# A change to a kernel

A Trainium2 kernel in raw Bass. Each change is traced through the code before it is run; then its result is given, and at the end why.

## The inputs

From the reference program:

~~~python
kernel_name = 'mk_gnn_ffn_d1_gnn_r8_b2bea6'
~~~

The reference program's inputs, by name, type and shape:

~~~text
x: float32 [1250, 512]
src: int32 [20000]
dst: int32 [20000]
edge_attr_64: float32 [20000, 64]
L0_gnn_W1: float32 [1088, 512]
L0_gnn_b1: float32 [512]
L0_gnn_W2: float32 [512, 512]
L0_gnn_b2: float32 [512]
L0_gnn_W3: float32 [1024, 512]
L0_gnn_b3: float32 [512]
L0_gnn_W4: float32 [512, 512]
L0_gnn_b4: float32 [512]
L0_gnn_gamma: float32 [512]
L0_gnn_beta: float32 [512]
L0_ffn_gate_weight: float32 [16, 512]
L0_ffn_w1: float32 [16, 256, 512]
L0_ffn_w2: float32 [16, 512, 256]
~~~

## The kernel

This version passes the check below. Parts that the changes do not touch are left out, as marked.

~~~python
from contextlib import ExitStack
import concourse.bass as bass
from concourse import mybir
F32 = mybir.dt.float32
F32R = mybir.dt.float32r
I32 = mybir.dt.int32
ALU = mybir.AluOpType
ACT = mybir.ActivationFunctionType
AX_X = mybir.AxisListType.X
NODES, HID, EDGES, EDIM = 1250, 512, 20000, 64
EXPERTS, FFN = 16, 256
P = 128
NB = 125
NE = NB + 1
BLOCKS = NODES // NB
KC = HID // P
# ... lines 17 to 26 left out
ROUTE_TILES = (TOP_K * NODES + EXPERTS * (P - 1)) // P
# ... lines 28 to 40 left out
def f32(ap):
    return ap.bitcast(F32)
def need(eng, sem, n):
    if not isinstance(n, int) or n > 0:
        eng.wait_ge(sem, n)
def item(i, c, slots=2, unroll=None):
    unroll = unroll or slots
    return i * unroll + c, c % slots, i * (unroll // slots) + c // slots
def within(n, count):
    return not isinstance(n, int) or 0 <= n < count
def steps(eng, step, first, last, lo, hi, unroll=2):
    for s in range(first, lo):
        step(0, s)
    with eng.Fori(0, (hi - lo + 1) // unroll) as i:
        for a in range(unroll):
            step(i, lo + a)
    for s in range(hi + 1, last + 1):
        step(0, s)
def gnn_ffn_kernel(nc, x, src, dst, edge_attr, W1, b1, W2, b2, W3, b3, W4, b4, gamma, beta, gate_w, w1, w2, out):
    top = ExitStack()
    with top:
# ... lines 62 to 69 left out
        def sb(name, shape, dt, ctx=top):
            return ctx.enter_context(nc.sbuf_tensor(name, shape, dt))
        ident = sb("ident", [P, P], F32)
        ones = sb("ones", [P, P], F32)
# ... lines 74 to 102 left out
def prologue(nc, T):
    x, src, dst, edge_attr = T["x"], T["src"], T["dst"], T["edge_attr"]
    W1, W2 = T["W1"], T["W2"]
    ident, ones, minus_r, plus_r, bias_r = T["ident"], T["ones"], T["minus_r"], T["plus_r"], T["bias_r"]
# ... lines 107 to 109 left out
    w1_raw, w1h, w1l = T["w_raw"], T["w1h"], T["w1l"]
# ... lines 111 to 113 left out
    with ctx:
        def sb(name, shape, dt):
            return ctx.enter_context(nc.sbuf_tensor(name, shape, dt))
        def pb(name, shape, dt=F32):
# ... lines 118 to 126 left out
        w2_raw = x_raw[:, 0:KC, :]
# ... lines 128 to 161 left out
        ps_t = pb("ps_t", [P, 2, 512])
        ps_a = pb("ps_a", [P, 2, 512])
        ps_b = pb("ps_b", [P, 2, 512])
        ps_m = pb("ps_m", [P, 512])
# ... lines 166 to 168 left out
        S = {n: sem(n) for n in names}
# ... lines 170 to 179 left out
        def _(sp):
# ... lines 181 to 183 left out
            for k in range(0, 2 * KC, KC):
                sp.dma_start(w1_raw[:, k:k + KC, :], W1[k * P:(k + KC) * P, :].rearrange("(k p) n -> p k n", p=P)).then_inc(w1_in[k // KC], 16)
# ... lines 186 to 193 left out
            sp.dma_start(w2_raw, W2.rearrange("(k p) n -> p k n", p=P)).then_inc(S["w2_in"], 16)
            def step(i, c):
                t, k, _ = item(i, c - 1)
                if within(t, BLOCKS):
                    sp.wait_ge(S["a_out"], t + 1)
                    sp.dma_start(src_rows[bass.ds(t, 1)].rearrange("a p d -> (a p) d"), tabs[:, k, 0, :]).then_inc(a_stored[k], 16)
                    sp.wait_ge(S["b_out"], t + 1)
                    sp.dma_start(dst_rows[bass.ds(t, 1)].rearrange("a p d -> (a p) d"), tabs[:, k, 1, :]).then_inc(b_stored[k], 16)
# ... lines 202 to 206 left out
        def _(pool):
# ... lines 208 to 227 left out
            for k in range(KC + KC // 2, 2 * KC):
                pool.wait_ge(S["w1_hi"], k + 1)
                nc.gpsimd.tensor_tensor(w1l[:, k, :], w1_raw[:, k, :], f32(w1h[:, k, :]), ALU.subtract).then_inc(S["w1_dst_lo"], 1)
# ... lines 231 to 233 left out
            def grouped():
# ... lines 235 to 243 left out
                with pool.If(unsorted > 0):
                    pool.wait_ge(S["pos_ready"], 1)
                    ea_cols = edge_attr.rearrange("(p j) d -> j p d", p=EP)
                    with pool.Fori(0, EJ) as j:
                        pool.dma_start(ea_row[:], ea_cols[bass.ds(j, 1)].rearrange("a p d -> (a p) d")).then_inc(S["scat_in"], 16)
                        nc.gpsimd.tensor_copy(rec_row[:], rec_i[:, bass.ds(j, 1), :].rearrange("p a r -> p (a r)")).then_inc(S["row_ready"], 1)
                        nc.gpsimd.tensor_copy(pos_row[:], pos_i[:, bass.ds(j, 1)]).then_inc(S["row_ready"], 1)
# ... lines 251 to 262 left out
            def step(i, c):
                t, k, _ = item(i, c)
                if within(t, BLOCKS) and not first_tiles(t):
                    pool.wait_ge(S["xn_ready"], t + 1)
                    need(pool, S["xt_tr"], t - 1)
                    nc.gpsimd.tensor_copy(xn_op[0:NB, k, :], xn_all[:, bass.ds(t, 1), :].rearrange("p a d -> p (a d)")).then_inc(S["op_ready"], 1)
# ... lines 269 to 283 left out
        def _(act):
            for n, b in enumerate(("b1", "b2", "b3", "b4")):
                act.dma_start(bias_raw[:, n, :], T[b].rearrange("(a n) -> a n", a=1).to_broadcast([2, HID])).then_inc(S["bias_in"], 16)
# ... lines 287 to 291 left out
            nc.scalar.activation(rs[:, 1, :], rs[:, 0, :], ACT.Exp, scale=-0.5).then_inc(S["rstd_ready"], 1)
            def w1_hi(half):
                act.wait_ge(w1_in[half], 16)
                for k in range(half * KC, (half + 1) * KC):
                    nc.scalar.activation(w1h[:, k, :], w1_raw[:, k, :], ACT.Copy).then_inc(S["w1_hi"], 1)
            w1_hi(0)
            def step(i, c):
                t, k, _ = item(i, c)
                if within(t, BLOCKS):
                    act.wait_ge(S["xt_tr"], t + 1)
                    need(act, S["b_ready"], t - 1)
                    nc.scalar.activation(xTh[:, k, :], ps_t[:, k, 0:KC * NE], ACT.Copy).then_inc(S["xT_hi"], 1)
                if isinstance(i, int) and c == 0:
                    act.wait_ge(S["bias_in"], 64)
                    nc.scalar.activation(bias_hi[:, 0, :], bias_raw[:, 0, :], ACT.Copy).then_inc(S["bias_hi_ready"], 1)
                    w1_hi(1)
                if isinstance(i, int) and c == 1:
                    nc.scalar.activation(bias_hi[:, 1:, :], bias_raw[:, 1:, :], ACT.Copy).then_inc(S["bias_hi_ready"], 1)
                t, k, used = item(i, c - 1)
                if within(t, BLOCKS):
                    act.wait_ge(S["a_ready"], t + 1)
                    need(act, a_stored[k], used * 16)
                    nc.scalar.activation(tabs[:, k, 0, :], ps_a[0:NB, k, :], ACT.Copy).then_inc(S["a_out"], 1)
                if isinstance(i, int) and c == 3:
                    act.wait_ge(S["w2_in"], 16)
                    nc.scalar.activation(W2h[:], w2_raw, ACT.Copy).then_inc(S["edge_hi"], 1)
                    act.wait_ge(S["wc_in"], 32)
                    nc.scalar.activation(Wch[:], wc_raw[:], ACT.Copy).then_inc(S["edge_hi"], 1)
            steps(act, step, 0, BLOCKS, 4, BLOCKS - 1)
        @block.vector
        def _(dve):
# ... lines 323 to 336 left out
            def normalised(first, end):
                for t in range(first, end):
                    nc.vector.tensor_scalar(xn_all[:, t, :], x_raw[0:NB, t, :], mv[:, t, 0:1], rs[:, 2, t:t + 1], ALU.subtract, ALU.mult).then_inc(S["xn_ready"], 1)
            normalised(0, 2)
            dve.wait_ge(S["const"], 1)
            for t in range(2):
                nc.vector.tensor_scalar(xn_op[0:NB, t, :], x_raw[0:NB, t, :], mv[:, t, 0:1], rs[:, 2, t:t + 1], ALU.subtract, ALU.mult).then_inc(S["op_ready"], 1)
            c.inc(nc.vector.tensor_copy(plus_r[:], ones[0:2, :]))
            c.inc(nc.vector.tensor_scalar(minus_r[:], ones[0:2, :], -1.0, None, ALU.mult))
            for k in range(KC):
                dve.wait_ge(S["w1_hi"], k + 1)
                nc.vector.tensor_tensor(w1l[:, k, :], w1_raw[:, k, :], f32(w1h[:, k, :]), ALU.subtract).then_inc(S["w1_lo"], 1)
            def bias_rows(first, end, ready):
# ... lines 350 to 353 left out
                nc.vector.scalar_tensor_tensor(out=bias_r[:, first:end, :], in0=hi, scalar=row_is1[0:2, 0:1], in1=raw,
                                               op0=ALU.mult, op1=ALU.add).then_inc(S["bias_ready"], 1)
# ... lines 356 to 395 left out
            def places():
                unsorted = dve.value_load(flag_i[0:1, 0:1], min_val=0, max_val=EDGES)
                with dve.If(unsorted > 0):
# ... lines 399 to 403 left out
                    nc.vector.tensor_tensor(rank[:, 0:BLOCKS, :], rank[:, 1:BLOCKS + 1, :], rank[:, 0:BLOCKS, :], ALU.subtract).then_inc(S["rank_step"], 1)
                    nc.vector.tensor_tensor(below[:, 0:BLOCKS, :], below[:, 1:BLOCKS + 1, :], below[:, 0:BLOCKS, :], ALU.subtract).then_inc(S["rank_step"], 1)
# ... lines 406 to 410 left out
                    nc.vector.tensor_tensor(rank[:, 0:BLOCKS, :], rank[:, 0:BLOCKS, :], below[:, 0:BLOCKS, :], ALU.mult).then_inc(S["rank_step"], 1)
# ... lines 412 to 415 left out
            def step(i, c):
                t, k, _ = item(i, c)
                if within(t, BLOCKS):
                    dve.wait_ge(S["xT_hi"], t + 1)
                    nc.vector.tensor_tensor(xTl[:, k, :], ps_t[:, k, 0:KC * NE], f32(xTh[:, k, :]), ALU.subtract).then_inc(S["xT_lo"], 1)
                if isinstance(i, int) and c == 0:
                    bias_rows(0, 1, 1)
                    for w in range(KC, KC + KC // 2):
                        dve.wait_ge(S["w1_hi"], w + 1)
                        nc.vector.tensor_tensor(w1l[:, w, :], w1_raw[:, w, :], f32(w1h[:, w, :]), ALU.subtract).then_inc(S["w1_dst_lo"], 1)
# ... lines 426 to 432 left out
                t, k, used = item(i, c - 1)
# ... lines 434 to 447 left out
        def _(pe):
            pe.wait_ge(S["const"], 1)
            def step(i, c):
# ... lines 451 to 476 left out
                if isinstance(i, int) and c == 2:
                    pe.wait_ge(S["cnt_ready"], 1)
                    nc.tensor.matmul(ps_m[:, 0:BLOCKS + 2], ones[0:EP, :], row_cnt[:], start=True, stop=True)
                    nc.tensor.matmul(ps_m[0:EP, 64:64 + BLOCKS + 2], tri[:], row_cnt[:], start=True, stop=True).then_inc(S["cnt_sum"], 1)
# ... lines 481 to 483 left out
def edge_phase(nc, T):
# ... lines 485 to 490 left out
    with ctx:
        def sb(name, shape, dt=F32):
# ... lines 493 to 519 left out
        S = {n: sem("e_" + n) for n in names}
# ... lines 521 to 531 left out
        def _(sp):
            def step(i, c):
                q, k, used = pair(i, c + 4)
                if within(q, PAIRS):
# ... lines 536 to 538 left out
                    for j in range(2):
                        first = sp.value_load(start_i[0:1, bass.ds(q * 2 + j, 1)], min_val=0, max_val=EDGES)
                        sp.dma_start(idx_sl[:, k, j, :], idx_scr[bass.ds(first, P), :]).then_inc(idx_in[k], 16)
                        sp.dma_start(ea_sl[:, k, j, :], ea_scr[bass.ds(first, P), :]).then_inc(ea_in[k], 16)
# ... lines 543 to 547 left out
        def _(pool):
# ... lines 549 to 554 left out
            def step(i, c):
                b, kb, b_used = pair(i, c + 2)
                g, kg, used = pair(i, c + 3)
                def source_rows():
                    pool.wait_ge(idx_in[kg], used * 32 + 32)
                    need(pool, S["pre_ready"], g - 1)
                    carry(g, 0, S["src_free"])
                    for j in range(2):
                        pool.indirect_dma_start(out=gath[:, kg, j, :], out_offset=None, in_=src_table[:, :],
                                                in_offset=bass.IndirectOffsetOnAxis(ap=idx_sl[:, kg, j, 0:1], axis=0)).then_inc(src_gath[kg], 16)
# ... lines 565 to 574 left out
                if within(b, PAIRS):
# ... lines 576 to 580 left out
                    nc.gpsimd.tensor_tensor(ea_hl[:, kb, :, EDIM:2 * EDIM], ea_sl[:, kb], f32(ea_hl[:, kb, :, 0:EDIM]), ALU.subtract).then_inc(S["split"], 1)
# ... lines 582 to 584 left out
                if within(q, PAIRS):
                    pool.wait_ge(S["msg_hi_ready"], q + 1)
                    need(pool, S["sum_ps"], q - 1)
                    nc.gpsimd.tensor_tensor(msg_lo[:, k], act2[:, k], f32(msg_hi[:, k]), ALU.subtract).then_inc(S["msg_lo_ready"], 1)
                for w in of_step(pool_parts, i, c):
                    pool.wait_ge(S["w3_hi"], hi_order.index(w) + 1)
                    nc.gpsimd.tensor_tensor(w3l[:, w, :], w_raw[:, w, :], f32(w3h[:, w, :]), ALU.subtract).then_inc(S["w3_lo"], 1)
            steps(pool, step, FIRST, LAST, LO, HI, UNROLL)
        @block.scalar
        def _(act):
            nc.scalar.preload_act_table_set(EXP_LN_SET)
            def step(i, c):
# ... lines 597 to 600 left out
                if second:
                    act.wait_ge(S["lin2_ps"], q2 + 1)
                    need(act, S["msg_lo_ready"], q2 - 1)
                    nc.scalar.activation(act2[:, k2], ps_2[:, k2], ACT.Exp, scale=-1.0).then_inc(S["exp2"], 1)
                r, kr, _ = pair(i, c - 1)
                if within(r, PAIRS):
                    act.wait_ge(S["hT_ps"], r + 1)
                    need(act, S["lin2_ps"], r - 1)
                    nc.scalar.activation(hTh[:, kr], ps_h[:], ACT.Copy).then_inc(S["hT_hi"], 1)
# ... lines 610 to 615 left out
                if first:
                    act.wait_ge(S["sq1"], q + 1)
                    nc.scalar.activation(act1[:, k], act1[:, k], ACT.Ln, bias=half_col[:], scale=0.5).then_inc(S["ln1"], 1)
                if second:
                    act.wait_ge(S["sq2"], q2 + 1)
                    nc.scalar.activation(act2[:, k2], act2[:, k2], ACT.Ln, bias=half_col[:], scale=0.5).then_inc(S["ln2"], 1)
                if first:
                    act.wait_ge(S["ln1"], q + 1)
                    nc.scalar.activation(act1[:, k], act1[:, k], ACT.Exp, scale=-1.0).then_inc(S["quot1"], 1)
# ... lines 625 to 629 left out
                if second:
                    act.wait_ge(S["ln2"], q2 + 1)
                    nc.scalar.activation(act2[:, k2], act2[:, k2], ACT.Exp, scale=-1.0).then_inc(S["quot2"], 1)
                for w in of_step(act_parts, i, c):
                    act.wait_ge(S["w3_in"], 16)
                    nc.scalar.activation(w3h[:, w, :], w_raw[:, w, :], ACT.Copy).then_inc(S["w3_hi"], 1)
            steps(act, step, FIRST, LAST, LO, HI, UNROLL)
        @block.vector
        def _(dve):
            def lo_parts(i, c):
                for w in of_step(dve_parts, i, c):
                    dve.wait_ge(S["w3_hi"], hi_order.index(w) + 1)
                    nc.vector.tensor_tensor(w3l[:, w, :], w_raw[:, w, :], f32(w3h[:, w, :]), ALU.subtract).then_inc(S["w3_lo"], 1)
            def step(i, c):
# ... lines 644 to 646 left out
                n, kn, used = pair(i, c + 1)
# ... lines 648 to 654 left out
                if within(g, PAIRS):
                    dve.wait_ge(S["quot2"], g + 1)
                    nc.vector.scalar_tensor_tensor(out=act2[:, kg], in0=act2[:, kg], scalar=1.0, in1=ps_2[:, kg],
                                                   op0=ALU.subtract, op1=ALU.mult).then_inc(S["msg_ready"], 1)
# ... lines 659 to 667 left out
                if within(n, PAIRS):
                    dve.wait_ge(S["lin1_ps"], n + 1)
                    dve.wait_ge(both_gath[kn], used * 32 + 32)
# ... lines 671 to 673 left out
                if within(a, PAIRS):
                    rows = []
                    for j in range(2):
                        b = dve.value_load(block_i[0:1, bass.ds(a * 2 + j, 1)], min_val=0, max_val=BLOCKS - 1)
                        rows.append(agg[:, bass.ds(b, 1), :].rearrange("p a d -> p (a d)"))
                r, kr, _ = pair(i, c - 1)
                if within(r, PAIRS):
                    dve.wait_ge(S["hT_hi"], r + 1)
                    nc.vector.tensor_tensor(hTl[:, kr], ps_h[:], f32(hTh[:, kr]), ALU.subtract).then_inc(S["hT_lo"], 1)
                for j in range(2):
# ... lines 684 to 687 left out
                    if within(g, PAIRS):
                        dve.wait_ge(S["dst_ready"], g + 1)
                        nc.vector.tensor_scalar(onehot[:, kg, j, :], iota_n[:], dloc[:, bass.ds(g * 2 + j, 1)], None, ALU.is_equal).then_inc(S["onehot_ready"], 1)
                if first:
                    dve.wait_ge(S["quot1"], q + 1)
                    nc.vector.scalar_tensor_tensor(out=act1[:, k], in0=act1[:, k], scalar=1.0, in1=pre[:, k],
                                                   op0=ALU.subtract, op1=ALU.mult).then_inc(S["h_ready"], 1)
                l, kl, lused = pair(i, c + 2)
                if within(l, PAIRS):
                    dve.wait_ge(idx_in[kl], lused * 32 + 32)
                    nc.vector.tensor_tensor(dloc[:, bass.ds(l * 2, 2)], idx_sl[:, kl, :, 2], block_off[:, bass.ds(l * 2, 2)], ALU.subtract).then_inc(S["dst_ready"], 1)
# ... lines 699 to 701 left out
            steps(dve, step, FIRST, LAST, LO, HI, UNROLL)
        @block.tensor
        def _(pe):
            def step(i, c):
# ... lines 706 to 708 left out
                def lin2(j, d, part, weights, last=False):
                    return nc.tensor.matmul(ps_2[:, kr, j, :], part[:, kr, j, d * P:(d + 1) * P], weights[:, d, :], start=False, stop=last)
                if within(n, PAIRS):
                    pe.wait_ge(S["split"], n + 1)
# ... lines 713 to 756 left out
            steps(pe, step, FIRST, LAST, LO, HI, UNROLL)
# ... lines 758 to 760 left out
def node_phase(nc, T):
# ... lines 762 to 765 left out
    E = EXPERTS
    KK = 2 * KC
    ctx = ExitStack()
    with ctx:
        def sb(name, shape, dt=F32):
            return ctx.enter_context(nc.sbuf_tensor(name, shape, dt))
        def pb(name, shape):
            return ctx.enter_context(nc.psum_tensor(name, shape, F32))
# ... lines 774 to 800 left out
        names = ("cat_zeroed u_zeroed first_op w4_in w4_hi w4_lo gb_in zeroed op_ready cat_ps cat_hi cat_lo lin_ps bounded exp sq ln quot "
                 "u_ready uT_ps uT_hi uT_lo out_ps y_ready xb_ready x1_ready y_stats y_scaled x1_stats post_y post_x var_y rstd_y var_x rstd_x xl_ready x1_done xlT_ps xlT_hi xlT_lo gate_in gateT_ps gate_hi gate_lo lg_ps lg_out").split()
        S = {n: sem(n) for n in names}
# ... lines 804 to 810 left out
        def _(sp):
            sp.dma_start(gate[:], T["gate_w"]).then_inc(S["gate_in"], 16)
            sp.dma_start(w_raw[:, 0:KC, :], T["W4"].rearrange("(k p) n -> p k n", p=P)).then_inc(S["w4_in"], 16)
            sp.dma_start(gamma_b[:], T["gamma"].rearrange("(a n) -> a n", a=1).to_broadcast([NB, HID])).then_inc(S["gb_in"], 16)
            sp.dma_start(beta_b[:], T["beta"].rearrange("(a n) -> a n", a=1).to_broadcast([NB, HID])).then_inc(S["gb_in"], 16)
            x_rows = T["x"].rearrange("(i p) d -> i p d", p=NB)
            xl_rows = xl_scr.rearrange("(i p) d -> i p d", p=NB)
            def step(i, c):
                z, kz, _ = item(i, c - 3)
                if within(z, BLOCKS):
                    sp.wait_ge(S["xl_ready"], z + 1)
                    sp.dma_start(xl_rows[bass.ds(z, 1)].rearrange("a p d -> (a p) d"), xl_op[0:NB, kz, :]).then_inc(xl_stored[kz], 16)
                t, k, _ = item(i, c + 1)
                if within(t, BLOCKS):
                    need(sp, S["x1_done"], t - 1)
                    sp.dma_start(x_sl[:, k, :], x_rows[bass.ds(t, 1)].rearrange("a p d -> (a p) d")).then_inc(x_in[k], 16)
            steps(sp, step, FIRST, LAST, LO, HI)
# ... lines 828 to 830 left out
        def _(pool):
# ... lines 832 to 834 left out
            def step(i, c):
                t, k, _ = item(i, c + 1)
                if within(t, BLOCKS) and not first_tile(t):
                    need(pool, S["cat_ps"], t - 1)
                    nc.gpsimd.tensor_copy(cat_op[0:NB, k, 0:HID], xn_all[:, bass.ds(t, 1), :].rearrange("p a d -> p (a d)"))
                    nc.gpsimd.tensor_copy(cat_op[0:NB, k, HID:2 * HID], agg[:, bass.ds(t, 1), :].rearrange("p a d -> p (a d)")).then_inc(S["op_ready"], 1)
                p, kp, used = item(i, c - 1)
                if within(p, BLOCKS):
                    pool.wait_ge(S["gb_in"], 32)
                    pool.wait_ge(x_in[kp], used * 16 + 16)
                    nc.gpsimd.tensor_tensor(x_sl[:, kp, :], x_sl[:, kp, :], beta_b[:], ALU.add).then_inc(S["xb_ready"], 1)
            steps(pool, step, FIRST, LAST, LO, HI)
        @block.scalar
        def _(act):
            nc.scalar.preload_act_table_set(EXP_LN_SET)
            act.wait_ge(S["cat_zeroed"], 1)
            nc.scalar.activation(cat_op[0:NB, 0, 0:HID], xn_all[:, 0, :], ACT.Copy).then_inc(S["first_op"], 1)
            act.wait_ge(S["gateT_ps"], 1)
            nc.scalar.activation(gateT[:, :, 0, :], ps_x[:, 0:KC * E].rearrange("p (q e) -> p q e", e=E), ACT.Copy).then_inc(S["gate_hi"], 1)
            def rstd(n, t, var, ready):
# ... lines 855 to 857 left out
                nc.scalar.activation(rs[:, n, 1:2], rs[:, n, 0:1], ACT.Exp, scale=-0.5).then_inc(S[ready], 1)
            def step(i, c):
                p, kp, _ = item(i, c - 2)
                if within(p, BLOCKS):
                    rstd(0, p, "var_y", "rstd_y")
                v, kv, _ = item(i, c - 1)
                if within(v, BLOCKS):
                    act.wait_ge(S["uT_ps"], v + 1)
                    need(act, S["out_ps"], v - 1)
                    nc.scalar.activation(uTh[:, kv, :], ps_v[:, 0:KC * NE], ACT.Copy).then_inc(S["uT_hi"], 1)
                t, k, _ = item(i, c)
                n, kn, _ = item(i, c + 1)
                if within(n, BLOCKS):
                    act.wait_ge(S["cat_ps"], n + 1)
                    need(act, S["lin_ps"], n - 1)
                    nc.scalar.activation(catTh[:, kn, :].rearrange("p (a n) -> p a n", a=2), ps_c[:, :, 0:KC * NE], ACT.Copy).then_inc(S["cat_hi"], 1)
                if first_tile(n):
                    act.wait_ge(S["w4_in"], 16)
                    for q in range(KC):
                        nc.scalar.activation(w4h[:, q, :], w_raw[:, q, :], ACT.Copy).then_inc(S["w4_hi"], 1)
# ... lines 878 to 883 left out
                z, _, _ = item(i, c - 4)
                if within(z, BLOCKS):
                    act.wait_ge(S["xlT_ps"], z + 1)
                    need(act, S["lg_ps"], z)
                    nc.scalar.activation(xlTh[:], ps_x[:, 0:KC * NE], ACT.Copy).then_inc(S["xlT_hi"], 1)
                if within(t, BLOCKS):
                    act.wait_ge(S["sq"], t + 1)
                    nc.scalar.activation(u[0:NB, k, :], u[0:NB, k, :], ACT.Ln, bias=half_col[0:NB, :], scale=0.5).then_inc(S["ln"], 1)
                    act.wait_ge(S["ln"], t + 1)
                    nc.scalar.activation(u[0:NB, k, :], u[0:NB, k, :], ACT.Exp, scale=-1.0).then_inc(S["quot"], 1)
                if within(p, BLOCKS):
                    act.wait_ge(S["x1_ready"], p + 1)
                    nc.scalar.activation(x1_all[:, bass.ds(p, 1), :].rearrange("p a d -> p (a d)"), y[:, kp, :], ACT.Copy).then_inc(S["x1_done"], 1)
                    rstd(1, p, "var_x", "rstd_x")
            steps(act, step, FIRST, LAST, LO, HI)
        @block.vector
        def _(dve):
# ... lines 901 to 904 left out
            nc.vector.tensor_tensor(gateT[:, :, 1, :], ps_x[:, 0:KC * E].rearrange("p (q e) -> p q e", e=E), f32(gateT[:, :, 0, :]), ALU.subtract).then_inc(S["gate_lo"], 1)
# ... lines 906 to 910 left out
            def step(i, c):
# ... lines 912 to 914 left out
                def newton(n, t, ready, name):
                    dve.wait_ge(S[ready], t * 2 + 2)
                    link(name, t * NEWTON + 1, nc.vector.tensor_tensor(rs[:, n, 2:3], rs[:, n, 1:2], rs[:, n, 1:2], ALU.mult))
                    link(name, t * NEWTON + 2, nc.vector.scalar_tensor_tensor(out=rs[:, n, 3:4], in0=mv[:, n, 1:2], scalar=EPS, in1=rs[:, n, 2:3],
                                                                              op0=ALU.add, op1=ALU.mult))
                    link(name, t * NEWTON + 3, nc.vector.tensor_scalar(rs[:, n, 4:5], rs[:, n, 3:4], -0.5, 1.5, ALU.mult, ALU.add))
                    link(name, t * NEWTON + 4, nc.vector.tensor_tensor(rs[:, n, 2:3], rs[:, n, 1:2], rs[:, n, 4:5], ALU.mult))
                def xl_lo():
                    w, _, _ = item(i, c - 4)
                    if within(w, BLOCKS):
                        dve.wait_ge(S["xlT_hi"], w + 1)
                        nc.vector.tensor_tensor(xlTl[:], ps_x[:, 0:KC * NE], f32(xlTh[:]), ALU.subtract).then_inc(S["xlT_lo"], 1)
                p, kp, _ = item(i, c - 2)
                yk = y[:, kp, :]
                if within(p, BLOCKS):
                    dve.wait_ge(S["out_ps"], p + 1)
                    nc.vector.tensor_tensor(yk, xn_all[:, bass.ds(p, 1), :].rearrange("p a d -> p (a d)"), ps_o[0:NB, kp, :], ALU.subtract).then_inc(S["y_ready"], 1)
# ... lines 932 to 936 left out
                z, kz, zused = item(i, c - 3)
                if within(z, BLOCKS):
# ... lines 939 to 941 left out
                    nc.vector.tensor_scalar(xl_op[0:NB, kz, :], y[:, kz, :], mv[:, 1, 0:1], rs[:, 1, 2:3], ALU.subtract, ALU.mult).then_inc(S["xl_ready"], 1)
                if within(p, BLOCKS):
                    dve.wait_ge(S["var_y"], p + 1)
                    nc.vector.scalar_tensor_tensor(out=yk, in0=yk, scalar=mv[:, 0, 0:1], in1=gamma_b[:], op0=ALU.subtract, op1=ALU.mult).then_inc(S["y_scaled"], 1)
                v, kv, _ = item(i, c - 1)
                if within(v, BLOCKS):
                    dve.wait_ge(S["uT_hi"], v + 1)
                    nc.vector.tensor_tensor(uTl[:, kv, :], ps_v[:, 0:KC * NE], f32(uTh[:, kv, :]), ALU.subtract).then_inc(S["uT_lo"], 1)
                l, _, _ = item(i, c - 5)
                if within(l, BLOCKS):
                    dve.wait_ge(S["lg_ps"], l + 1)
                    nc.vector.tensor_copy(lg[:, bass.ds(l, 1), :].rearrange("p a e -> p (a e)"), ps_x[0:NB, 0:2 * E]).then_inc(S["lg_out"], 1)
                n, kn, _ = item(i, c + 1)
                if within(n, BLOCKS):
                    dve.wait_ge(S["cat_hi"], n + 1)
                    nc.vector.tensor_tensor(catTl[:, kn, :].rearrange("p (a n) -> p a n", a=2), ps_c[:, :, 0:KC * NE],
                                            f32(catTh[:, kn, :]).rearrange("p (a n) -> p a n", a=2), ALU.subtract).then_inc(S["cat_lo"], 1)
                t, k, _ = item(i, c)
                if first_tile(n):
                    for q in range(KC):
                        dve.wait_ge(S["w4_hi"], q + 1)
                        nc.vector.tensor_tensor(w4l[:, q, :], w_raw[:, q, :], f32(w4h[:, q, :]), ALU.subtract).then_inc(S["w4_lo"], 1)
# ... lines 964 to 969 left out
                if within(p, BLOCKS):
# ... lines 971 to 973 left out
                    nc.vector.scalar_tensor_tensor(out=yk, in0=yk, scalar=rs[:, 0, 2:3], in1=x_sl[:, kp, :], op0=ALU.mult, op1=ALU.add).then_inc(S["x1_ready"], 1)
# ... lines 975 to 982 left out
                if within(t, BLOCKS):
                    dve.wait_ge(S["quot"], t + 1)
                    nc.vector.scalar_tensor_tensor(out=u[0:NB, k, :], in0=u[0:NB, k, :], scalar=1.0, in1=ps_u[0:NB, k, :],
                                                   op0=ALU.subtract, op1=ALU.mult).then_inc(S["u_ready"], 1)
            steps(dve, step, FIRST, LAST, LO, HI)
        @block.tensor
        def _(pe):
# ... lines 990 to 994 left out
            def step(i, c):
                t, k, _ = item(i, c)
# ... lines 997 to 1009 left out
                v, kv, _ = item(i, c - 1)
# ... lines 1011 to 1016 left out
                n, kn, _ = item(i, c + 1)
# ... lines 1018 to 1026 left out
                l, _, _ = item(i, c - 5)
# ... lines 1028 to 1036 left out
                z, kz, _ = item(i, c - 4)
# ... lines 1038 to 1055 left out
            steps(pe, step, FIRST, LAST, LO, HI)
def ffn_phase(nc, T):
    ident, ones, tri, lg = T["ident"], T["ones"], T["tri"], T["lg"]
    x1_all, xl_scr, route_scr, out = T["x1_all"], T["xl_scr"], T["route_scr"], T["out"]
    E, FC, RT = EXPERTS, FFN // P, ROUTE_TILES
    WS = 4
    GB = 512 // NB
    ctx = ExitStack()
    with ctx:
        def sb(name, shape, dt=F32):
            return ctx.enter_context(nc.sbuf_tensor(name, shape, dt))
        def pb(name, shape):
            return ctx.enter_context(nc.psum_tensor(name, shape, F32))
        def sem(name):
            return ctx.enter_context(nc.semaphore("f_" + name))
        w1Th = sb("w1Th", [P, E, KC, FFN], F32R)
        w1Tl = sb("w1Tl", [P, E, KC, FFN], F32R)
# ... lines 1073 to 1094 left out
        empty = sb("empty", [RT, P], I32)
        iota_r = sb("iota_r", [P, RT])
        reach = sb("reach", [P, RT, E])
        expert_f = sb("expert_f", [P, RT])
        expert_i = sb("expert_i", [P, RT], I32)
        route_i = sb("route_i", [RT, P], I32)
        route_f = sb("route_f", [RT, P])
        valid = sb("valid", [P, RT])
        row_i = sb("row_i", [P, RT], I32)
        gwT = sb("gwT", [E, NODES])
        w_raw = sb("f_w_raw", [P, WS, FC * HID])
        w1_raw = w_raw[:].rearrange("p s (c d) -> p s c d", c=FC)
        w2_raw = w_raw[:].rearrange("p s (q f) -> p s q f", q=KC)
        carrier = sb("f_carrier", [1, 2])
        row_sl = sb("row_sl", [P, 2, 1], I32)
        xg = sb("xg", [P, 2, HID])
        xgTh = sb("xgTh", [P, 2, HID], F32R)
        xgTl = sb("xgTl", [P, 2, HID], F32R)
        hs = sb("hs", [P, 2, FFN])
        hsum = sb("hsum", [P, FC, E])
        hm = sb("hm", [P, FC, E])
        spread_hm = sb("spread_hm", [P, 2, FC, P])
# ... lines 1117 to 1123 stand in the diff
        ps_b = pb("f_ps_b", [P, 512])
# ... lines 1125 to 1131 stand in the diff
        block = ctx.enter_context(nc.Block())
        FIRST, LAST, LO, HI, UNROLL = -3, RT + 2, 4, RT - 4, 4
        def tile(i, c):
            return item(i, c, unroll=UNROLL)
        def bank(k, f):
            return (ps_t, ps_s)[k % 2][:, f, :]
        def flat(ap):
            return ap.rearrange("p a b -> p (a b)")
        @block.sync
        def _(sp):
            w1_rows = T["w1"].rearrange("e (c p) d -> e p c d", p=P)
            w2_rows = T["w2"].rearrange("e (q p) f -> e p q f", p=P)
            def load_w1(i, c):
                e, k, _ = item(i, c, WS)
                need(sp, S["w1T_ps"], (e - (WS - 1)) * FC)
                sp.dma_start(w1_raw[:, k], w1_rows[bass.ds(e, 1)].rearrange("a p c d -> (a p) c d")).then_inc(w1_in[k], 16)
            steps(sp, load_w1, 0, E - 1, WS, E - 1, WS)
            def load_w2(i, c):
# ... lines 1150 to 1156 stand in the diff
                sp.wait_ge(S["res_done"], t + 1)
                sp.dma_start(out[t * NB:(t + 1) * NB, :], x1_all[:, t, :]).then_inc(S["res_out"], 16)
            sp.wait_ge(S["res_out"], 16 * BLOCKS)
        @block.gpsimd
        def _(pool):
            nc.gpsimd.iota(order[:], [[-1, E]], base=E, channel_multiplier=0, allow_small_or_imprecise_dtypes=True).then_inc(S["const"], 1)
            nc.gpsimd.iota(token1[:], [[NB, BLOCKS]], base=1, channel_multiplier=1).then_inc(S["const"], 1)
            nc.gpsimd.iota(iota_r[:], [[1, RT]], base=0, channel_multiplier=0, allow_small_or_imprecise_dtypes=True).then_inc(S["const"], 1)
            nc.gpsimd.memset(empty[:], 0).then_inc(S["const"], 1)
            nc.gpsimd.memset(hsum[:], 0.0).then_inc(S["const"], 1)
            pool.wait_ge(S["const"], 5)
            pool.dma_start(route_scr.rearrange("(t p) a -> t (p a)", p=P), empty[:]).then_inc(S["empty_out"], 16)
            pool.wait_ge(S["empty_out"], 16)
            pool.wait_ge(S["pos_ready"], 1)
            for s in range(TOP_K):
                for b in range(BLOCKS):
                    pool.indirect_dma_start(out=route_scr[:, :], out_offset=bass.IndirectOffsetOnAxis(ap=pos_i[:, s, b:b + 1], axis=0),
                                            in_=token1[:, b:b + 1], in_offset=None).then_inc(S["scattered"], 16)
            pool.wait_ge(S["scattered"], 16 * TOP_K * BLOCKS)
            pool.dma_start(route_i[:], route_scr.rearrange("(t p) a -> t (p a)", p=P)).then_inc(S["route_in"], 16)
            def step(i, c):
                g, k, _ = tile(i, c + 2)
                if within(g, RT):
                    pool.wait_ge(S["row_ready"], g + 1)
                    need(pool, S["xgT_ps"], g - 1)
                    pool.wait_ge(S["carried"], g + 1)
                    nc.gpsimd.tensor_tensor(carrier[:, 0:1], carrier[:, 1:2], carrier[:, 1:2], ALU.add).then_inc(S["carried"], 1)
                    pool.indirect_dma_start(out=xg[:, k, :], out_offset=None, in_=xl_scr[:, :],
# ... lines 1185 to 1190 stand in the diff
                e, e_slot, _ = item(i, c, WS)
                for f in range(FC):
                    act.wait_ge(S["w1T_ps"], e * FC + (f + 1))
                    nc.scalar.activation(w1Th[:, bass.ds(e, 1), :, f * P:(f + 1) * P].rearrange("p a q f -> p (a q) f"),
                                         bank(e_slot, f).rearrange("p (q f) -> p q f", q=KC), ACT.Copy).then_inc(S["w1T_hi"], 1)
            def softmax_exp():
                act.wait_ge(S["diff"], 1)
                nc.scalar.activation(wt[:, 1, :], wt[:, 0, :], ACT.Exp).then_inc(S["exp_out"], 1)
            steps(act, hi_w1, 0, E - 1, 4, E - 1, 4)
            softmax_exp()
            act.wait_ge(S["gw_ps"], 1)
            for n, ps in enumerate((ps_n[0:E, 0, :], ps_n[0:E, 1, :], ps_b[0:E, :])):
                cols = slice(n * GB * NB, min((n + 1) * GB, BLOCKS) * NB)
                nc.scalar.activation(gwT[:, cols], ps[:, 0:cols.stop - cols.start], ACT.Copy).then_inc(S["gw_out"], 1)
            def step(i, c):
                n, kn, _ = tile(i, c + 1)
                if within(n, RT):
                    act.wait_ge(S["xgT_ps"], n + 1)
                    need(act, S["h_ps"], n - 1)
                    nc.scalar.activation(xgTh[:, kn, :], ps_t[:, kn, :], ACT.Copy).then_inc(S["xgT_hi"], 1)
                t, k, _ = tile(i, c)
                if within(t, RT):
                    act.wait_ge(S["h_ps"], t + 1)
                    need(act, S["sum_ps"], t - 1)
                    nc.scalar.activation(hs[:, k, :], ps_n[:, k, 0:FFN], ACT.Silu).then_inc(S["h_act"], 1)
            steps(act, step, FIRST, LAST, LO, HI, UNROLL)
            def diagonal(i, c):
                e, k, _ = item(i, c, WS)
                need(act, S["mean_ps"], e - 1)
                for f in range(FC):
                    ins = nc.scalar.activation(spread_hm[:, k % 2, f, :], ident[:], ACT.Copy, scale=hm[:, f, bass.ds(e, 1)])
# ... lines 1222 to 1229 stand in the diff
            def spread(ap):
                return ap.unsqueeze(2).to_broadcast([NB, BLOCKS, E])
            orders = order[:].unsqueeze(1).to_broadcast([NB, BLOCKS, E])
            dve.wait_ge(S["const"], 5)
            def largest(src, n, hot):
                c.step(nc.vector.tensor_reduce(out=best[:, n, :], in_=src, axis=AX_X, op=ALU.max))
                c.step(nc.vector.tensor_tensor(rank_a[:], src, spread(best[:, n, :]), ALU.is_equal))
                c.step(nc.vector.tensor_tensor(rank_a[:], rank_a[:], orders, ALU.mult))
                c.step(nc.vector.tensor_reduce(out=best[:, 2 + n, :], in_=rank_a[:], axis=AX_X, op=ALU.max))
                c.step(nc.vector.tensor_tensor(hot, orders, spread(best[:, 2 + n, :]), ALU.is_equal))
            c.step(nc.vector.tensor_tensor(logit[:], lg[:, :, 0:E], lg[:, :, E:2 * E], ALU.add))
            largest(logit[:], 0, hot1[:])
            c.step(nc.vector.scalar_tensor_tensor(out=flat(rank_b[:]), in0=flat(hot1[:]), scalar=-1e30, in1=flat(logit[:]), op0=ALU.mult, op1=ALU.add))
            largest(rank_b[:], 1, hot2[:])
            nc.vector.tensor_tensor(wt[:, 0, :], best[:, 1, :], best[:, 0, :], ALU.subtract).then_inc(S["diff"], 1)
# ... lines 1245 to 1247 left out
            c.inc(nc.vector.tensor_tensor_scan(out=flat(seen[:]), data0=ones[0:NB, 0:1].to_broadcast([NB, E * BLOCKS]), data1=flat(mask[:]), initial=0.0,
                                               op0=ALU.mult, op1=ALU.add))
            c.inc(nc.vector.tensor_tensor_scan(out=mscan[:], data0=ones[0:NB, 0:E], data1=msum[:], initial=0.0, op0=ALU.mult, op1=ALU.add))
            dve.wait_ge(S["cnt_ps"], 1)
            c.step(nc.vector.tensor_copy(cnt[:], ps_m[:, 0:E]))
# ... lines 1253 to 1255 left out
            c.step(nc.vector.tensor_tensor_scan(out=tend[:], data0=ones[:, 0:E], data1=ntile[:], initial=0.0, op0=ALU.mult, op1=ALU.add))
            c.step(nc.vector.tensor_tensor(base[:], tend[0:NB, :], ntile[0:NB, :], ALU.subtract))
            c.step(nc.vector.scalar_tensor_tensor(out=base[:], in0=base[:], scalar=float(P), in1=ps_m[0:NB, 64:64 + E], op0=ALU.mult, op1=ALU.add))
            c.step(nc.vector.tensor_tensor(base[:], base[:], mscan[:], ALU.subtract))
            c.step(nc.vector.scalar_tensor_tensor(out=base[:], in0=msum[:], scalar=-1.0, in1=base[:], op0=ALU.add, op1=ALU.add))
            c.step(nc.vector.tensor_tensor(seen[:], seen[:], base[:].unsqueeze(2).to_broadcast([NB, E, BLOCKS]), ALU.add))
            for s, (hot, rank) in enumerate(((hot1, rank_a), (hot2, rank_b))):
                c.step(nc.vector.tensor_tensor(rank[:], hot[:], seen[:].rearrange("p e b -> p b e"), ALU.mult))
                c.step(nc.vector.tensor_reduce(out=pos_f[:, s, :], in_=rank[:], axis=AX_X, op=ALU.add))
            nc.vector.tensor_copy(flat(pos_i[:]), flat(pos_f[:])).then_inc(S["pos_ready"], 1)
            c.step(nc.vector.tensor_tensor(reach[:], iota_r[:].unsqueeze(2).to_broadcast([P, RT, E]), tend[:].unsqueeze(1).to_broadcast([P, RT, E]), ALU.is_ge))
# ... lines 1267 to 1270 left out
            def lo_w1(i, c):
                e, e_slot, _ = item(i, c, WS)
                for f in range(FC):
                    dve.wait_ge(S["w1T_hi"], e * FC + (f + 1))
                    part = (slice(None), bass.ds(e, 1), slice(None), slice(f * P, (f + 1) * P))
                    nc.vector.tensor_tensor(w1Tl[part].rearrange("p a q f -> p (a q) f"), bank(e_slot, f).rearrange("p (q f) -> p q f", q=KC),
                                            f32(w1Th[part]).rearrange("p a q f -> p (a q) f"), ALU.subtract).then_inc(S["w1T_lo"], 1)
            steps(dve, lo_w1, 0, E - 1, 4, E - 1, 4)
# ... lines 1279 to 1281 left out
            c.step(nc.vector.tensor_tensor(wt[:, 2, :], wt[:, 3, :], wt[:, 1, :], ALU.mult))
            c.inc(nc.vector.tensor_tensor(hot1[:], hot1[:], spread(wt[:, 3, :]), ALU.mult))
            c.step(nc.vector.tensor_tensor(hot2[:], hot2[:], spread(wt[:, 2, :]), ALU.mult))
# ... lines 1285 to 1288 left out
            c.inc(nc.vector.tensor_scalar(valid[:], ps_m[:, 0:RT], 0.0, None, ALU.is_gt))
            nc.vector.tensor_scalar(row_i[:], ps_m[:, 0:RT], -1.0, 0.0, ALU.add, ALU.max).then_inc(S["rows_ready"], 1)
            dve.wait_ge(S["rows_ready"], 1)
            c.wait()
            def step(i, c):
                g, k, used = tile(i, c + 3)
                if within(g, RT):
                    need(dve, gathered[k], used * 16)
                    nc.vector.tensor_copy(row_sl[:, k, :], row_i[:, bass.ds(g, 1)]).then_inc(S["row_ready"], 1)
                m, km, _ = tile(i, c - 3)
                if within(m, RT):
                    e = dve.value_load(expert_i[0:1, bass.ds(m, 1)], min_val=0, max_val=E - 1)
                    cols = hsum[:, :, bass.ds(e, 1)].rearrange("p f a -> p (f a)")
                    dve.wait_ge(S["sum_ps"], m + 1)
                    need(dve, S["summed"], m)
                    nc.vector.tensor_tensor(cols, cols, ps_s[:, km, 0:FC], ALU.add).then_inc(S["summed"], 1)
                n, kn, _ = tile(i, c + 1)
                if within(n, RT):
                    dve.wait_ge(S["xgT_hi"], n + 1)
                    nc.vector.tensor_tensor(xgTl[:, kn, :], ps_t[:, kn, :], f32(xgTh[:, kn, :]), ALU.subtract).then_inc(S["xgT_lo"], 1)
            steps(dve, step, FIRST, LAST, LO, HI, UNROLL)
            dve.wait_ge(S["summed"], RT)
# ... lines 1311 to 1325 stand in the diff
                nc.vector.tensor_tensor(x1_all[:, t, :], x1_all[:, t, :], ps, ALU.add).then_inc(S["res_done"], 1)
        @block.tensor
        def _(pe):
            pe.wait_ge(S["mask_ready"], 1)
            nc.tensor.matmul(ps_m[:, 0:E], ones[0:NB, :], msum[:], start=True, stop=True)
            nc.tensor.matmul(ps_m[0:NB, 64:64 + E], tri[:], msum[:], start=True, stop=True).then_inc(S["cnt_ps"], 1)
            def transposes(i, c):
                e, k, used = item(i, c, WS)
                pe.wait_ge(w1_in[k], used * 16 + 16)
                for f in range(FC):
                    need(pe, S["w1T_lo"], (e - 2) * FC + (f + 1))
                    for q in range(KC):
                        ins = nc.tensor.transpose(bank(k, f)[:, q * P:(q + 1) * P], w1_raw[:, k, f, q * P:(q + 1) * P], ident[:])
                    ins.then_inc(S["w1T_ps"], 1)
            steps(pe, transposes, 0, E - 1, WS, E - 1, WS)
            pe.wait_ge(S["gw_ready"], 1)
            for b in range(BLOCKS):
                ps = (ps_n[0:E, 0, :], ps_n[0:E, 1, :], ps_b[0:E, :])[b // GB]
                ins = nc.tensor.transpose(ps[:, b % GB * NB:(b % GB + 1) * NB], gw[:, b, :], ident[0:NB, 0:NB])
            ins.then_inc(S["gw_ps"], 1)
            pe.wait_ge(S["route_ready"], 1)
            nc.tensor.transpose(ps_m[:, 0:RT], route_f[:], ident[0:RT, 0:RT]).then_inc(S["route_ps"], 1)
# ... lines 1348 to 1351 left out
            def step(i, c):
                t, k, _ = tile(i, c)
                if within(t, RT):
                    e = pe.value_load(expert_i[0:1, bass.ds(t, 1)], min_val=0, max_val=E - 1)
                n, kn, used = tile(i, c + 1)
                if within(n, RT):
                    pe.wait_ge(gathered[kn], used * 16 + 16)
                    need(pe, S["xgT_lo"], n - 1)
                    for q in range(KC):
                        ins = nc.tensor.transpose(ps_t[:, kn, q * P:(q + 1) * P], xg[:, kn, q * P:(q + 1) * P], ident[:])
                    ins.then_inc(S["xgT_ps"], 1)
                m, km, _ = tile(i, c - 2)
                if within(m, RT):
                    pe.wait_ge(S["h_act"], m + 1)
                    need(pe, S["summed"], m - 1)
                    for f in range(FC):
                        ins = nc.tensor.matmul(ps_s[:, km, f:f + 1], hs[:, km, f * P:(f + 1) * P], valid[:, bass.ds(m, 1)], start=True, stop=True)
                    ins.then_inc(S["sum_ps"], 1)
                if within(t, RT):
                    wh = w1Th[:, bass.ds(e, 1), :, :].rearrange("p a q f -> p (a q) f")
                    wl = w1Tl[:, bass.ds(e, 1), :, :].rearrange("p a q f -> p (a q) f")
                    pe.wait_ge(S["xgT_lo"], t + 1)
                    need(pe, S["h_act"], t - 1)
                    for q in range(KC):
                        hi, lo = xgTh[:, k, q * P:(q + 1) * P], xgTl[:, k, q * P:(q + 1) * P]
                        nc.tensor.matmul(ps_n[:, k, 0:FFN], hi, wh[:, q, :], start=(q == 0), stop=False)
                        nc.tensor.matmul(ps_n[:, k, 0:FFN], hi, wl[:, q, :], start=False, stop=False)
                        ins = nc.tensor.matmul(ps_n[:, k, 0:FFN], lo, wh[:, q, :], start=False, stop=(q == KC - 1))
                    ins.then_inc(S["h_ps"], 1)
            steps(pe, step, FIRST, LAST, LO, HI, UNROLL)
            def means(i, c):
# ... lines 1383 to 1389 stand in the diff
            steps(pe, means, 0, E - 1, WS, E - 1, WS)
            pe.wait_ge(S["y_done"], E)
# ... lines 1392 to 1402 stand in the diff
def kernel(**inputs):
    import numpy as _np
    import concourse.bacc as _bacc
    from concourse import mybir as _mybir
    from concourse.bass_utils import run_bass_kernel_spmd as _run
    nc = _bacc.Bacc("TRN2", target_bir_lowering=False, num_devices=1)
    arrays, args = {}, []
    for name in _INS:
        a = _np.ascontiguousarray(inputs[name])
        arrays[f"in_{name}_dram"] = a
        args.append(nc.dram_tensor(f"in_{name}_dram", a.shape, _mybir.dt.from_np(a.dtype), kind="ExternalInput").ap())
    for i, (shape, dtype) in enumerate(_OUTS):
        dt = _mybir.dt.from_np(_np.dtype(dtype))
        args.append(nc.dram_tensor(f"out_{i}_dram", shape, dt, kind="ExternalOutput").ap())
    gnn_ffn_kernel(nc, *args)
    r = _run(nc, [arrays], core_ids=[0])
    return r.results[0]["out_0_dram"]
~~~

## The check

Each version is built for the chip and then run in the instruction-level simulator with its race detector on. The run must end, and the outputs must be finite and agree with the reference within bounds. A version can fail by a data race, a semaphore race, a deadlock, NaN or inf, wrong values, a read of memory that it has not written, or a refusal by the build. The simulator fills memory that was never written with NaN and refuses most reads of bytes that still belong to an earlier tile.

## Change 1, to the kernel above

~~~diff
--- before.py
+++ after.py
@@ -1117,7 +1117,9 @@
         junk_y = xg[:].rearrange("p s d -> p (s d)").rearrange("p (q f) -> p q f", q=KC)
         y_col = sb("y_col", [P, 2, KC])
         yT = sb("yT", [P, KC, E])
-        y = w1_raw[0:E, 0, 0, :]
+        ROWS = 2 * 32 + E
+        gw3 = w1Th[0:ROWS].rearrange("p e q f -> p (e q f)")[:, 0:NODES + NE - NB]
+        y3 = xgTh[0:ROWS, 0, :]
         ps_t = pb("f_ps_t", [P, 2, 512])
         ps_n = pb("f_ps_n", [P, 2, 512])
         ps_s = pb("f_ps_s", [P, 2, 512])
@@ -1125,7 +1127,7 @@
         ps_m = pb("f_ps_m", [P, 512])
         names = ("const empty_out step hot_ready diff exp_out gw_ready mask_ready cnt_ps pos_ready scattered route_in route_ready route_ps rows_ready tiles_ready "
                  "gw_ps gw_out w1T_ps w1T_hi w1T_lo zeroed row_ready xgT_ps xgT_hi xgT_lo h_ps h_act sum_ps summed hm_ready carried "
-                 "spread mean_ps y_step y_done yT_ps y_out res_ps res_done res_out").split()
+                 "spread mean_ps y_step y_done yT_ps out_zeroed gw3_hi gw3_lo y3_hi y3_lo res_ps res_done res_out").split()
         S = {n: sem(n) for n in names}
         w1_in, w2_in = ([sem(f"{n}{k}") for k in range(WS)] for n in ("w1_in", "w2_in"))
         gathered = [sem(f"gathered{k}") for k in range(2)]
@@ -1150,7 +1152,7 @@
                 e, k, _ = item(i, c, WS)
                 if isinstance(e, int) and e < WS:
                     sp.wait_ge(S["w1T_ps"], E * FC)
-                need(sp, S["y_done"], e - (WS - 1))
+                need(sp, S["y_step"], (e - (WS - 1)) * KC)
                 sp.dma_start(w2_raw[:, k], w2_rows[bass.ds(e, 1)].rearrange("a p q f -> (a p) q f")).then_inc(w2_in[k], 16)
             steps(sp, load_w2, 0, E - 1, WS, E - 1, WS)
             for t in range(BLOCKS):
@@ -1185,6 +1187,11 @@
                                             in_offset=bass.IndirectOffsetOnAxis(ap=row_sl[:, k, 0:1], axis=0)).then_inc(gathered[k], 16)
             nc.gpsimd.memset(carrier[:], 0.0).then_inc(S["carried"], 1)
             steps(pool, step, FIRST, LAST, LO, HI, UNROLL)
+            pool.wait_ge(S["h_ps"], RT)
+            for part in (gw3, y3):
+                nc.gpsimd.tensor_scalar(part, ones[0:ROWS, 0:1].to_broadcast(list(part.shape)), 0.0, None, ALU.mult).then_inc(S["out_zeroed"], 1)
+            pool.wait_ge(S["gw3_hi"], 2)
+            nc.gpsimd.tensor_tensor(gw3[64:64 + E, 0:NODES], gwT[:], f32(gw3[0:E, 0:NODES]), ALU.subtract).then_inc(S["gw3_lo"], 1)
         @block.scalar
         def _(act):
             def hi_w1(i, c):
@@ -1222,8 +1229,13 @@
                 ins.then_inc(S["spread"], 1)
             act.wait_ge(S["hm_ready"], 1)
             steps(act, diagonal, 0, E - 1, WS, E - 1, WS)
+            act.wait_ge(S["out_zeroed"], 2)
+            for r in (0, 32):
+                nc.scalar.activation(gw3[r:r + E, 0:NODES], gwT[:], ACT.Copy).then_inc(S["gw3_hi"], 1)
             act.wait_ge(S["yT_ps"], 1)
-            nc.scalar.activation(y, ps_m[0:E, :], ACT.Copy).then_inc(S["y_out"], 1)
+            nc.scalar.activation(y3[0:E, :], ps_m[0:E, :], ACT.Copy).then_inc(S["y3_hi"], 1)
+            act.wait_ge(S["y3_hi"], 1)
+            nc.scalar.activation(y3[64:64 + E, :], f32(y3[0:E, :]), ACT.Copy).then_inc(S["y3_hi"], 1)
         @block.vector
         def _(dve):
             c = Count(dve, S["step"])
@@ -1311,15 +1323,21 @@
             nc.vector.tensor_tensor(hm[:], hsum[:], inv[:].unsqueeze(1).to_broadcast([P, FC, E]), ALU.mult).then_inc(S["hm_ready"], 1)
             def output(i, c):
                 e, k, used = item(i, c, WS)
-                dve.wait_ge(w2_in[k], used * 16 + 16)
-                dve.wait_ge(S["mean_ps"], e + 1)
-                need(dve, S["y_step"], e * KC)
-                for q in range(KC):
-                    nc.vector.tensor_tensor_reduce(out=junk_y[:, q, :], in0=w2_raw[:, k, q, :], in1=ps_n[:, k % 2, 0:FFN], scale=1.0, scalar=0.0,
-                                                   op0=ALU.mult, op1=ALU.add, accum_out=y_col[:, k % 2, q:q + 1]).then_inc(S["y_step"], 1)
-                dve.wait_ge(S["y_step"], e * KC + KC)
-                nc.vector.tensor_copy(yT[:, :, bass.ds(e, 1)].rearrange("p q a -> p (q a)"), y_col[:, k % 2, :]).then_inc(S["y_done"], 1)
-            steps(dve, output, 0, E - 1, WS, E - 1, WS)
+                if within(e, E):
+                    dve.wait_ge(w2_in[k], used * 16 + 16)
+                    dve.wait_ge(S["mean_ps"], e + 1)
+                    need(dve, S["y_step"], e * KC)
+                    need(dve, S["y_done"], e - 1)
+                    for q in range(KC):
+                        nc.vector.tensor_tensor_reduce(out=junk_y[:, q, :], in0=w2_raw[:, k, q, :], in1=ps_n[:, k % 2, 0:FFN], scale=1.0, scalar=0.0,
+                                                       op0=ALU.mult, op1=ALU.add, accum_out=y_col[:, k % 2, q:q + 1]).then_inc(S["y_step"], 1)
+                d, kd, _ = item(i, c - 1, WS)
+                if within(d, E):
+                    dve.wait_ge(S["y_step"], d * KC + KC)
+                    nc.vector.tensor_copy(yT[:, :, bass.ds(d, 1)].rearrange("p q a -> p (q a)"), y_col[:, kd % 2, :]).then_inc(S["y_done"], 1)
+            steps(dve, output, 0, E, WS, E - 1, WS)
+            dve.wait_ge(S["y3_hi"], 1)
+            nc.vector.tensor_tensor(y3[32:32 + E, :], ps_m[0:E, :], f32(y3[0:E, :]), ALU.subtract).then_inc(S["y3_lo"], 1)
             for t in range(BLOCKS):
                 dve.wait_ge(S["res_ps"], t + 1)
                 ps = (ps_t[0:NB, t % 2, :], ps_s[0:NB, t % 2, :])[t // 2 % 2]
@@ -1383,7 +1401,7 @@
                 e, k, _ = item(i, c, WS)
                 k = k % 2
                 pe.wait_ge(S["spread"], e + 1)
-                need(pe, S["y_done"], e - 1)
+                need(pe, S["y_step"], (e - 1) * KC)
                 for f in range(FC):
                     ins = nc.tensor.matmul(ps_n[:, k, f * P:(f + 1) * P], ones[:], spread_hm[:, k, f, :], start=True, stop=True)
                 ins.then_inc(S["mean_ps"], 1)
@@ -1392,11 +1410,13 @@
             for q in range(KC):
                 ins = nc.tensor.transpose(ps_m[0:E, q * P:(q + 1) * P], yT[:, q, :], ident[:])
             ins.then_inc(S["yT_ps"], 1)
-            pe.wait_ge(S["y_out"], 1)
+            pe.wait_ge(S["gw3_lo"], 1)
+            pe.wait_ge(S["y3_hi"], 2)
+            pe.wait_ge(S["y3_lo"], 1)
             for t in range(BLOCKS):
                 need(pe, S["res_done"], t - 3)
-                ps = (ps_t[0:NB, t % 2, :], ps_s[0:NB, t % 2, :])[t // 2 % 2]
-                nc.tensor.matmul(ps, gwT[:, t * NB:(t + 1) * NB], y, start=True, stop=True).then_inc(S["res_ps"], 1)
+                ps = (ps_t[0:NE, t % 2, :], ps_s[0:NE, t % 2, :])[t // 2 % 2]
+                nc.tensor.matmul(ps, gw3[:, t * NB:t * NB + NE], y3, start=True, stop=True).then_inc(S["res_ps"], 1)
 _INS = ["x", "src", "dst", "edge_attr_64", "L0_gnn_W1", "L0_gnn_b1", "L0_gnn_W2", "L0_gnn_b2", "L0_gnn_W3", "L0_gnn_b3",
         "L0_gnn_W4", "L0_gnn_b4", "L0_gnn_gamma", "L0_gnn_beta", "L0_ffn_gate_weight", "L0_ffn_w1", "L0_ffn_w2"]
 _OUTS = [((NODES, HID), "float32")]
~~~

### Trace

1. The hunks.
- H1: `y` goes. `ROWS` = 80. `gw3` views `w1Th[0:80]`, columns 0:1251. `y3` views `xgTh[0:80, 0, :]`. Both are F32R.
- H2: `y_out` is replaced by `out_zeroed gw3_hi gw3_lo y3_hi y3_lo`.
- H3: the SP `w2_raw` slot wait moves from `y_done` to `y_step`.
- H4: Pool zeroes `gw3` and `y3`, then writes `gw3[64:80]`.
- H5: ACT writes `gw3[0:16]`, `gw3[32:48]`, `y3[0:16]`, `y3[64:80]`.
- H6: the DVE `yT` copy lags one step, and DVE writes `y3[32:48]`.
- H7: PE `means` waits on `y_step` for `ps_n`.
- H8: the final matmul gets new waits, K = 80 and output rows `0:NE`.

2. H3. Do loads overwrite `w2_raw` too early? Expert e uses slot e % 4, last read by the four reduces of expert e-4. Those bring `y_step` to (e-3)·4, and the wait is `(e - (WS - 1)) * KC`. For e=4 it is 4, for e=9 it is 24, and for e=15 it is 48, of a total of 64. The copy never reads `w2_raw`, so `y_step` covers the slot.

3. H7. The `means` matmuls for e write bank `ps_n[:, e % 2]`, last read by the reduces of e-2, which end at (e-1)·4. The wait `(e - 1) * KC` gives 4 for e=2 and 56 for e=15. DVE reads e-1 from the other bank meanwhile. `spread` for e needs `mean_ps` ≥ e-1, which depends on no copy but those of earlier experts, so no cycle forms.

4. H6 loop. `steps(dve, output, 0, E, 4, 15, 4)` runs c=0..3 statically, then 3 trips of c=4..7 (e=4..15, d=3..14), then c=16.
- c=0: d=-1 fails `within`.
- c=16: e=16 is skipped, and d=15 waits for `y_step` ≥ 64 and copies.
- `y_done` ends at 16, which meets `pe.wait_ge(S["y_done"], E)`.
- For d, `kd` = (c-1) % 4, so `kd % 2` equals d % 2, the slot that the reduces of d wrote.

5. Is `y_col[:, e % 2]` overwritten before copy e-2 has read it? Copy e-2 is issued in step e-1 and brings `y_done` to e-1. The new line `need(dve, S["y_done"], e - 1)` waits for exactly that: 1 at e=2, 14 at e=15. `junk_y` rewrites stay behind `need(dve, S["y_step"], e * KC)`. Copy d runs beside the reduces of d+1, which write the other slot.

6. H4 zeroing. Who last touched `w1Th` and `xgTh[:, 0]`? The PE tile matmuls read both, and the last one raises `h_ps` to RT. The Trainium skill, PSUM page, states that matmuls start and complete in program order, so `pool.wait_ge(S["h_ps"], RT)` covers every PE read. The DVE reads of `xgTh` precede `xgT_lo`, which PE waits on for each t. The `lo_w1` reads of `w1Th` come earlier on DVE, before `rows_ready` and the step loop that feeds `h_ps`. `junk_y` lives in `xg`, a separate tensor. The zero value is `ones` × 0.0, which is finite, and both operands are in SBUF, which suits Pool.

7. H5 for `gw3`. `act.wait_ge(S["out_zeroed"], 2)` needs both increments, so the copies follow both zeroings. `gwT` was written by ACT with `gw_out`. Lines 1348 to 1351 are left out. If PE waits on `gw_out` there, then `h_ps` followed by `out_zeroed` orders the read. PE overwrites `ps_n` in its step loop, so the passing code needed some such order. Outputs start at partitions 0 and 32 with 16 rows each.

8. Pool subtract. `pool.wait_ge(S["gw3_hi"], 2)` follows both ACT copies and, through them, the zeroing of rows 64:80. The inputs `gwT[:]` and `gw3[0:E]` both start at partition 0, and the output starts at 64. The Trainium skill, GPSIMD Engine Reference, gives core k partitions 16k to 16k+15 for ordinary compute, with every core working on its own partitions. By that page's mapping, input rows 0:16 belong to core 0 and output rows 64:80 to core 4. The page does not say that the build refuses a shifted output, nor what such an instruction writes. This stays an open risk of refusal.

9. `y3` writes and `ps_m`.
- ACT waits for `yT_ps` ≥ 1, reads `ps_m[0:16]`, and raises `y3_hi` to 1.
- ACT then waits for 1, copies `y3[0:16]` to `y3[64:80]` (SBUF only), and raises `y3_hi` to 2.
- Could `y3_hi` ≥ 1 be met by the second increment? No, since the second instruction is behind the wait for 1.
- DVE waits for `y3_hi` ≥ 1, so its `ps_m` read follows ACT's finished read and PE's transposes. No two engines share the bank at once.
- DVE writes rows 32:48 while ACT writes 64:80, which are disjoint, and both only read 0:16.
- The zeroing reaches DVE through ACT's `out_zeroed` wait.
- The DVE subtract has one PSUM input and one SBUF input, so the two-SBUF-input quadrant rule is not engaged.

10. Values. The matmul contracts over 80 partitions.
- Rows 0:16 give gw_hi·y_hi, rows 32:48 give gw_hi·y_lo, and rows 64:80 give gw_lo·y_hi.
- Rows 16:32 and 48:64 are zero in both operands.
- Only the lo·lo term is dropped, which is the product of two rounding residues.
- All writers use the F32R view, and both matmul operands are F32R.

11. H8 shapes. The lhsT is `gw3[:, t*125 : t*125+126]`. For t=0 the columns are 0:126, and for t=9 they are 1125:1251. Column 1250 lies inside the view and was zeroed, since the view has width 1251. The output is [126, 512] fp32, one bank. Row 125 holds the next block's first node and is never read, because DVE takes `0:NB`. Each matmul has `start=True`, and bank reuse at t is held by `res_done` ≥ t-3.

12. H8 waits. `gw3_lo` ≥ 1 implies `gw3_hi` = 2. `y3_hi` ≥ 2 and `y3_lo` ≥ 1 cover the three row groups of `y3`. The removed `y_out` wait also carried `yT_ps`, and `y3_hi` carries it now. Deadlock check: Pool needs `h_ps` = RT, which PE gives before `means`. ACT reaches `out_zeroed` after all 16 spreads, so `means`, `y_done` and `yT_ps` do not wait on the new code. Four more semaphores are added, and no SBUF is added.

13. Weighing. Every new cross-engine and same-engine access is closed by a printed wait, and the counts end at reachable values. The riskiest access is Pool's overwrite of `w1Th` and `xgTh`, closed by `pool.wait_ge(S["h_ps"], RT)`. Next comes the `y_col` reuse, closed by `need(dve, S["y_done"], e - 1)`. What remains is a possible refusal of the partition-shifted Pool subtract or of the 80-row float32r matmul, and no printed line makes either certain. The forecast is a pass, with refusal as the next most likely outcome.

Verdict before the run: it passes the check (chance of passing: 66 in 100).

### Result

The version passed the check.

## Why change 1 passed

A near version failed with a data race:

~~~text
PsumBankConflict: PSUM bank conflict (core 0): DVE READ(f_ps_m) and the earlier Activation READ(f_ps_m) both use PSUM bank 7, partitions 0-31, and nothing orders them: the earlier instruction is Activation instruction #1061 and engine DVE is only synchronized with Activation instructions through #1060.
Prior Instruction I-6624 : ACT Activation out=[dt.float32r@xgTh_set+65536:[[1024, 16], [1, 512]]] in=[dt.float32@f_ps_m_set:[[512, 16], [1, 512]], 0, 1, 0] func=ActivationFunctionType.Copy  update:S[f_y3_hi]++1
[cut]
~~~

From that version to this one:

~~~diff
--- before.py
+++ after.py
@@ -1234,6 +1234,7 @@
                 nc.scalar.activation(gw3[r:r + E, 0:NODES], gwT[:], ACT.Copy).then_inc(S["gw3_hi"], 1)
             act.wait_ge(S["yT_ps"], 1)
-            for r in (0, 64):
-                nc.scalar.activation(y3[r:r + E, :], ps_m[0:E, :], ACT.Copy).then_inc(S["y3_hi"], 1)
+            nc.scalar.activation(y3[0:E, :], ps_m[0:E, :], ACT.Copy).then_inc(S["y3_hi"], 1)
+            act.wait_ge(S["y3_hi"], 1)
+            nc.scalar.activation(y3[64:64 + E, :], f32(y3[0:E, :]), ACT.Copy).then_inc(S["y3_hi"], 1)
         @block.vector
         def _(dve):
~~~

The tightest place is the bank of `ps_m`, read by two engines after `yT_ps`. The Trainium skill, page PSUM, states that two engines on one bank × quadrant at once collide, read against read included; the message applies the same rule.

Here ACT reads `ps_m[0:E, :]` once, and that instruction raises `y3_hi` to 1. So `dve.wait_ge(S["y3_hi"], 1)` puts DVE's read for `y3[32:32 + E, :]` after ACT's only read. The second copy takes `f32(y3[0:E, :])` from SBUF, behind `act.wait_ge(S["y3_hi"], 1)`, and stays out of PSUM.

In the near version `for r in (0, 64)` read `ps_m` twice. A wait for 1 covers only the first read, which fits "only synchronized with Activation instructions through #1060". The unordered read #1061, I-6624, writes at `xgTh_set+65536`, and 65536 / 1024 = row 64: the r = 64 copy. Rows 0:16 lie in the message's partitions 0-31. The message is cut before the DVE instruction; it is likely the `y3_lo` subtract. The DVE wait lies outside the differing lines; it suffices in the passing version because the second PSUM read is gone. A chip run: not run.

The trace in hindsight. Step 9 decided it: it set DVE's `ps_m` read behind ACT's single finished read, the pair that the near version broke, though step 13 ranked Pool's overwrite and the `y_col` reuse as riskier. Step 7 rested on left-out lines for ACT's read of `gwT`, and step 6 leaned on DVE issue order for the `lo_w1` reads. The result settles those orders for the race detector, and shows that the build accepts the partition-shifted Pool subtract and the 80-row float32r matmul, with values in bounds in the simulator. What the shifted Pool subtract of step 8 writes on a chip is not run.

To carry over. When a change makes ACT and DVE both read one PSUM bank and quadrant, count each engine's reads of it and check that the other engine's wait value covers the last one, not only the first increment of a shared semaphore.
